# A change to a kernel

A Trainium2 kernel in raw Bass. Each change is traced through the code before it is run; then its result is given, and at the end why.

## The inputs

From the reference program:

~~~python
kernel_name = 'mk_recurrent_d1_jaxref_r8_5d26f3'
~~~

The reference program's inputs, by name, type and shape:

~~~text
L0_attn_input_states: float32 [1, 1024, 512]
L0_attn_in_proj_w: float32 [18560, 512]
L0_attn_conv_w: float32 [10240, 1, 4]
L0_attn_conv_b: float32 [10240]
L0_attn_dt_bias: float32 [128]
L0_attn_A_log: float32 [128]
L0_attn_D: float32 [128]
L0_attn_norm_w: float32 [8192]
L0_attn_out_w: float32 [512, 8192]
L0_ffn_W_base: float32 [512, 512]
L0_ffn_b_base: float32 [512]
L0_ffn_W_router: float32 [8, 512]
L0_ffn_A: float32 [8, 16, 512]
L0_ffn_B: float32 [8, 512, 16]
~~~

## The kernel

This version passes the check below. Parts that the changes do not touch are left out, as marked.

~~~python
from contextlib import ExitStack
import concourse.bass as bass
from concourse import mybir
ALU = mybir.AluOpType
ACT = mybir.ActivationFunctionType
F32 = mybir.dt.float32
F32R = mybir.dt.float32r
U32 = mybir.dt.uint32
AX = mybir.AxisListType
P = 128
L = 1024
HID = 512
KT = HID // P
H, HP, N, G, K = 128, 64, 128, 8, 4
INTER = H * HP
CS = 128
NC = L // CS
HALF = L // 2
CH = HALF // CS
GH = H // G
NP = INTER // G // P
NT = 2 + 2 * NP
AHEAD = 3
EPS = 1e-5
E_, R_ = 8, 16
# ... lines 26 to 32 stand in the diff
        def sem(name):
            return ctx.enter_context(nc.semaphore(name))
        ps = ctx.enter_context(nc.psum_tensor("pro_ps", [P, 8, 512], F32))
        xin = sb("xin", [P, NC, HID])
        ident, mhalf = c["ident"], c["mhalf"]
# ... lines 38 to 41 left out
        wdt, wdth, wdtl = sb("wdt", [P, KT * P]), sb("wdth", [P, KT * P], F32R), sb("wdtl", [P, KT * P], F32R)
        RA = E_ * R_ + E_
        wra, wrah, wral = sb("wra", [P, KT * RA]), sb("wrah", [P, KT * RA], F32R), sb("wral", [P, KT * RA], F32R)
        wb, wbh, wbl = sb("wb", [P, KT * HID]), sb("wbh", [P, KT * HID], F32R), sb("wbl", [P, KT * HID], F32R)
        bt = sb("bt", [P, HID])
        bb = sb("bb", [P, HID])
        hpar = sb("hpar", [P, 2])
        eA = sb("eA", [P, 1])
# ... lines 50 to 67 stand in the diff
        s_const = sem("p_const")
        s_stat, s_ve, s_rstd, s_xn = sem("stat"), sem("ve_s"), sem("rstd_s"), sem("xn")
        s_hi, s_lo = sem("wsplit_hi"), sem("wsplit_lo")
        s_xh, s_xl = sem("xn_hi"), sem("xn_lo")
        s_fill = sem("p_fill")
        s_dv, s_da = sem("dt_dve"), sem("dt_act")
        s_T = sem("T_out")
# ... lines 75 to 90 stand in the diff
            sp.dma_start(xin[:, 0, :], d["x"][0]).then_inc(s_x[0], 16)
            sp.dma_start(wdt[:, :], d["wdt"]).then_inc(s_wd, 16)
            for m in range(1, NC):
                sp.dma_start(xin[:, m, :], d["x"][m]).then_inc(s_x[m], 16)
            sp.dma_start(hpar[:, :], d["hpar"]).then_inc(s_par, 16)
            sp.dma_start(wra[:, :], d["wra"]).then_inc(s_wr, 16)
            sp.dma_start(wb[:, :], d["wb"]).then_inc(s_wb, 16)
            sp.dma_start(bt[:, :], d["bt"]).then_inc(s_bt, 16)
            sp.dma_start(bb[:, :], d["bb"].broadcast_to([P, HID])).then_inc(s_bt, 16)
            for n in range(AHEAD):
                if n >= 2:
# ... lines 102 to 119 stand in the diff
            pool.wait_ge(s_const, 1)
            pool.affine_select(out=ident[:, :], in_=ident[:, :], compare_op=ALU.not_equal, fill=1.0, base=0,
                               pattern=[[-1, P]], channel_multiplier=1).then_inc(s_const, 1)
            pool.memset(mhalf[:, :], -0.5).then_inc(s_const, 1)
# ... lines 124 to 140 left out
            pool.memset(c["tri"][:, :], 1.0).then_inc(s_const, 1)
            pool.memset(c["ones"][:, :], 1.0).then_inc(s_const, 1)
            pool.tensor_tensor(pick[:, :], ident[:, 0:GH], ident[:, GH:2 * GH], ALU.add).then_inc(s_const, 1)
            pool.wait_ge(s_const, 16)
# ... lines 145 to 212 stand in the diff
                act.wait_ge(loaded, 16)
# ... lines 214 to 224 stand in the diff
            act.wait_ge(s_par, 16)
            act.activation(eA[:, :], hpar[:, 1:2], ACT.Exp).then_inc(s_da, 1)
# ... lines 227 to 256 stand in the diff
            def link(ins):
                chain[0] += 1
                ins.then_inc(s_dv, 1)
                dve.wait_ge(s_dv, chain[0])
            for b in range(2):
# ... lines 262 to 268 left out
                dve.tensor_scalar(ve[:, hb], mv[:, hb, 1], EPS, None, ALU.add).then_inc(s_ve, 1)
            for m in range(NC):
# ... lines 271 to 297 stand in the diff
            def route(ins):
                nr[0] += 1
                ins.then_inc(s_rt, 1)
# ... lines 301 to 307 stand in the diff
            route(dve.tensor_tensor(msk[:, :, :], experts, per_token(mif[:, :, 0:1]), ALU.is_equal))
            route(dve.tensor_tensor(tmp[:, :, :], experts, per_token(mif[:, :, 1:2]), ALU.is_equal))
# ... lines 310 to 312 left out
            route(dve.tensor_reduce(sm[:, :], ex[:, :, :], AX.X, ALU.add))
            route(dve.reciprocal(rs[:, :], sm[:, :]))
# ... lines 315 to 328 stand in the diff
            dve.wait_ge(s_stat, 2 * NC + 2)
            dve.scalar_tensor_tensor(dt[:, :], v[:, :], 0.0, rr[:, :], ALU.max, ALU.add).then_inc(s_stat, 1)
# ... lines 331 to 333 left out
            dve.wait_ge(s_const, 5)
            link(dve.tensor_tensor_scan(cum[:, :], reset[:, :], w1[:, :], 0.0, ALU.mult, ALU.add))
# ... lines 336 to 375 stand in the diff
            per[name], early[name] = per_group, before
# ... lines 377 to 384 stand in the diff
        sT = sb("sTg", [P, 3, NC, GH])
        cdec = sb("cdecg", [P, NC, GH])
        cg = sb("cg", [P, L], F32R)
        raw = sb("raw", [P, K - 1 + L])
# ... lines 389 to 410 stand in the diff
        OW_POOL = 4
        cpar_in, cpar_half = sem("cpar_in", 16), sem("cpar_half", 1)
        cpar_b_in, cpar_b_half = sem("cpar_b_in", 16), sem("cpar_b_half", 1)
        wraw_in = [sem(f"wraw_in{i}", 16 * NT // 2, 16 * ((AHEAD + 1 - i) // 2)) for i in range(2)]
# ... lines 415 to 421 left out
        scores, s_out = sem("scores", 2), sem("scores_out", 2)
# ... lines 423 to 430 stand in the diff
        gated, squared, sq_added = sem("gated", 2 * NP), sem("squared", 2 * NP), sem("sq_added", 2 * NP)
# ... lines 432 to 435 left out
        const, const_dve = sem("const"), sem("const_dve")
# ... lines 437 to 439 left out
        def need(eng, event, g, k, back=0):
            s, name = event
            n = per[name]
            k -= back * n + early[name]
            if isinstance(g, int):
                if g * n + k > 0:
                    eng.wait_ge(s, g * n + k)
            elif n + k > 0:
                eng.wait_ge(s, g * n + k)
        def did(ins, event):
            ins.then_inc(event[0], 1)
        def sl(h):
            return slice(h * HALF, (h + 1) * HALF)
        def bank(b):
# ... lines 454 to 460 stand in the diff
        def ow_low(p):
            return ow_r[:, p, :]
        def g_high(m):
            if m % 4 == 0:
                return gh[:, :]
            if m % 4 == 1:
                return sc_r[:, :]
# ... lines 468 to 486 stand in the diff
                sp.dma_start(cdec[:, :, :], d["cdec"][:, bass.ds(g * GH, GH)].unsqueeze(0)
                             .broadcast_to([P, NC, GH])).then_inc(sc_in[0], 16)
                for s in range(2):
                    sp.dma_start(cg[s * GH:(s + 1) * GH, :].bitcast(F32), d["hl"][s, bass.ds(g * GH, GH), :])\
                        .then_inc(sc_in[0], 16)
                sp.dma_start(dn[:, :, :], d["dn"][g]).then_inc(dn_in[0], 16)
                load_w(g, 5)
                need(sp, conv, g, 3)
                sp.dma_start(cpar_b[:, :], d["cpar_b"][g + 1]).then_inc(cpar_b_in[0], 16)
                need(sp, out_made, g, 0)
                sp.dma_start(ow[:, :, :], d["owt"][g]).then_inc(ow_in[0], 16)
# ... lines 498 to 507 stand in the diff
                    need(sp, x_turned, G, 0)
                if m >= 2:
                    sp.wait_ge(fin_add[0], m - 1)
                sp.dma_start(xc[:, 0, sl(m % 2)], d["g2"][m]).then_inc(fin_in[m % 2][0], 16)
# ... lines 512 to 516 left out
            sp.dma_start(d["out"][NC - 1], th[:, sl((NC - 1) % 2)]).then_inc(fin_st[(NC - 1) % 2][0], 16)
            for i in range(2):
                sp.wait_ge(fin_st[i][0], 16 * NC // 2)
# ... lines 520 to 526 stand in the diff
                need(pool, w_hi, g, n + 1)
                did(pool.tensor_tensor(wl[:, n % 3, :], wraw[:, n % 2, :], wh[:, n % 3, :], ALU.subtract), w_lo)
# ... lines 529 to 558 left out
            def group(g, first):
                if not first:
                    gate(g, NP - 1, 1, 1)
                if not first:
                    add_sq(g, NP - 1, 0, 1)
                    add_sq(g, NP - 1, 1, 1)
                low(g, 3)
                low(g, 4)
                if not first:
                    norm(g, 1)
                low(g, 5)
                need(pool, sc_in, g, 64)
                for p in range(NP):
                    xdl_(g, p, 0)
                    if p:
                        gate(g, p - 1, 1)
                    if 6 + 2 * p < NT + AHEAD:
                        low(g, 6 + 2 * p)
                    xdl_(g, p, 1)
                    if p:
                        add_sq(g, p - 1, 0)
                        add_sq(g, p - 1, 1)
                    if 7 + 2 * p < NT + AHEAD:
                        low(g, 7 + 2 * p)
                    if p == NP - 1:
                        low_out(g, 0)
                        low_out(g, 1)
                    gate(g, p, 0)
                for i in range(2, OW_POOL):
                    low_out(g, i)
# ... lines 589 to 602 left out
        def _(pe):
            def project(g, n, h):
# ... lines 605 to 612 left out
                for k in range(KT):
                    for wt, xt in split_terms(wh, wl, xnh, xnl):
                        mm = pe.matmul(bank(h), wt[:, n % 3, k * P:(k + 1) * P], xt[:, k, sl(h)],
                                       start=i == 0, stop=i == 3 * KT - 1)
                        i += 1
# ... lines 618 to 624 stand in the diff
            def output(g, m, back):
# ... lines 626 to 654 left out
            def turn_x(g, p, h):
# ... lines 656 to 660 left out
                for c in range(CH):
# ... lines 662 to 678 stand in the diff
                    need(pe, s_out, g, 2)
# ... lines 680 to 686 left out
            def intra(g, p, h, back=0):
# ... lines 688 to 692 left out
                for c in range(CH):
                    for a in range(2):
                        mm = pe.matmul(bank(6)[a * HP:(a + 1) * HP, chunk(c)],
# ... lines 696 to 698 left out
            def inter(g, p, h, back=0):
# ... lines 700 to 708 stand in the diff
# ... lines 709 to 731 left out
                for p in range(NP):
# ... lines 733 to 735 left out
                    if p:
                        intra(g, p - 1, 1)
# ... lines 738 to 744 stand in the diff
                    spread_(g, p, 1, 1)
# ... lines 746 to 752 stand in the diff
# ... lines 753 to 764 left out
        def _(act):
# ... lines 766 to 777 left out
            def tanh(g, t):
                need(act, conv, g, 3 * t + 3)
                did(act.activation(th[:, :], acc[:, :], ACT.Tanh), tanh_x)
            def tanh_gate(g, p, h):
                need(act, projected, g, 2 * (3 + 2 * p) + h + 1)
# ... lines 783 to 800 stand in the diff
                did(act.activation(sqb[:, h, :], gT[:, p, sl(h)], ACT.Square), squared)
# ... lines 802 to 830 left out
            def group(g, first):
# ... lines 832 to 862 left out
                for p in range(NP):
                    more = p + 1 < NP
                    if 6 + 2 * p < NT + AHEAD:
# ... lines 866 to 872 stand in the diff
# ... lines 873 to 878 left out
# ... lines 879 to 885 stand in the diff
# ... lines 886 to 899 left out
        def _(dve):
# ... lines 901 to 944 left out
            def carry(g, p, h):
# ... lines 946 to 948 left out
# ... lines 949 to 961 stand in the diff
                        n += 1
            def decayed_scores(g, p, h, a):
                need(dve, decay, g, 4 * p + 2 * h + a + 1)
# ... lines 965 to 979 stand in the diff
                did(dve.tensor_tensor(ow_low(p), ow[:, p, :], ow_high(p), ALU.subtract), ow_lo_dve)
# ... lines 981 to 997 left out
            def group(g, first):
# ... lines 999 to 1033 left out
                for p in range(NP):
# ... lines 1035 to 1048 left out
                    if more:
                        silu(g, 3 + p)
                        silu_gate(g, p + 1, 0)
# ... lines 1052 to 1058 stand in the diff
            low_g(G, 0, 1)
# ... lines 1060 to 1073 left out
def build(nc, d):
    d["hl"] = nc.dram_tensor("cum_parts", (2, H, L), F32).ap()
    d["sT"] = nc.dram_tensor("token_scalars", (G, P, 3 * NC * GH), F32).ap()
    d["cdec"] = nc.dram_tensor("chunk_decays", (NC, H), F32).ap()
    d["g2"] = nc.dram_tensor("ffn_factor", (NC, P, HID), F32).ap()
    with ExitStack() as ctx:
        xnh = ctx.enter_context(nc.sbuf_tensor("xnT_hi", [P, KT, L], F32R))
# ... lines 1081 to 1095 stand in the diff
        return w.reshape(-1, P, KT, P).transpose(0, 3, 2, 1)
# ... lines 1097 to 1103 left out
    gt, xt, bt, ct = (tiles(t) for t in (gate, xs, b, c))
    pairs = np.stack([xt.reshape(G, NP, P, KT, P), gt.reshape(G, NP, P, KT, P)], 2).reshape(G, 2 * NP, P, KT, P)
    wt = np.concatenate([bt[:, None], ct[:, None], pairs], 1).reshape(G * NT, P, KT * P)
    wt = np.concatenate([wt, np.zeros((AHEAD, P, KT * P), w.dtype)])
# ... lines 1108 to 1114 left out
    dn = np.stack([dcol, a["L0_attn_norm_w"].reshape(G, NP, P)], 1).transpose(0, 3, 1, 2)
# ... lines 1116 to 1137 left out
~~~

## The check

Each version is built for the chip and then run in the instruction-level simulator with its race detector on. The run must end, and the outputs must be finite and agree with the reference within bounds. A version can fail by a data race, a semaphore race, a deadlock, NaN or inf, wrong values, a read of memory that it has not written, or a refusal by the build. The simulator fills memory that was never written with NaN and refuses most reads of bytes that still belong to an earlier tile. The race detector takes semaphore waits and drains, with what follows from them, as order. Queue order serves between TensorE's matmuls and transposes, except in the row-tile case below; on another engine it does not order a compute instruction's write after an earlier compute instruction's read, whatever the distance. It also counts as data races, when nothing orders them, two engines on one PSUM bank and 32-partition quadrant, reads included; two matmuls from different row tiles of one tiling mode into one bank and quadrant; and two Pool instructions in which different Q7 cores both read or both write the same 16 partitions, the cores being counted from each operand's start partition. A wait on an engine's compute instruction covers its earlier compute instructions. Most reads of SBUF or PSUM bytes last written under another tensor's name are refused, padding included.

## Change 1, to the kernel above

~~~diff
--- before.py
+++ after.py
@@ -26,7 +26,11 @@
 LORA_SCALE = 2.0
 def split_terms(hi, lo, xhi, xlo):
     return ((hi, xhi), (hi, xlo), (lo, xhi))
-def prologue(nc, d, xnh, xnl, c, w):
+def two_types(nc, ctx, name, shape):
+    place = -(-nc.sbuf_base // 32) * 32
+    plain = ctx.enter_context(nc.sbuf_tensor(name, shape, F32))
+    return plain, nc.alloc_sbuf_tensor_at(name + "_r", shape, F32R, offset=place)
+def prologue(nc, d, xnh, xnl, c, w, stored):
     with ExitStack() as ctx:
         def sb(name, shape, dt=F32):
             return ctx.enter_context(nc.sbuf_tensor(name, shape, dt))
@@ -50,18 +54,26 @@
         reset = sb("reset", [P, L])
         v, u, w1, lnw, d1, e0, rr = (sb(n, [P, L]) for n in ("dv", "du", "dw", "dln", "dd", "de", "dr"))
         dt, cum = sb("dt", [P, L]), sb("cum", [P, L])
-        chi, clo = sb("chi", [P, L], F32R), sb("clo", [P, L], F32R)
-        cdec = sb("cdecp", [P, NC])
-        sT = sb("sT", [P, G, 3, NC, GH])
+        place = [c["late"]]
+        def late(name, shape, dt=F32):
+            t = nc.alloc_sbuf_tensor_at(name, shape, dt, offset=place[0])
+            n = 4
+            for s in shape[1:]:
+                n *= s
+            place[0] += n
+            return t
+        chi, clo = late("chi", [P, L], F32R), late("clo", [P, L], F32R)
+        cdec = late("cdecp", [P, NC])
+        sT = late("sT", [P, G, 3, NC, GH])
+        ff = late("ff", [P, NC, HID])
+        hwT, th = late("hwT", [P, L]), late("fth", [P, 2, HID])
+        hr = sb("hr", [P, NC, RA])
         hs = sb("hs", [P, NC, E_ * R_])
-        hwT = sb("hwT", [P, L])
-        lg, mx, ex, msk, tmp = (sb(n, [P, NC, E_]) for n in ("lg", "mx", "ex", "msk", "tmp8"))
+        mx, ex, msk, tmp = (sb(n, [P, NC, E_]) for n in ("mx", "ex", "msk", "tmp8"))
         mi = sb("mi", [P, NC, E_], U32)
         mif = sb("mif", [P, NC, E_])
         iot = sb("iot", [P, E_])
         sm, rs = sb("sm", [P, NC]), sb("rsm", [P, NC])
-        th = sb("fth", [P, 2, HID])
-        ff = sb("ff", [P, NC, HID])
         pick = sb("pick", [P, GH])
         s_x = [sem(f"x_loaded{m}") for m in range(NC)]
         s_wd, s_wr, s_wb, s_par, s_bt = (sem(n) for n in ("wdt_in", "wra_in", "wb_in", "par_in", "bt_in"))
@@ -75,16 +87,26 @@
         s_ra, s_rt, s_rx = sem("ra_out"), sem("route"), sem("route_exp")
         s_hw = sem("hwT_out")
         s_ff, s_th, s_f2 = sem("ff_sum"), sem("ff_tanh"), sem("ff_done")
-        s_st = sem("p_store")
-        s_base = sem("ffn_base")
         s_aw, s_ah, s_al = [sem("ahead_in0"), sem("ahead_in1")], sem("ahead_hi"), sem("ahead_lo")
         block = ctx.enter_context(nc.Block())
-        FX, FD, FR, FF, FT, FH, FL = 0, 8, 10, 18, 26, 32, 34
-        def bank(f):
-            return ps[:, f % 8, :]
+        order = ([("x", m, m) for m in range(NC)]
+                 + [("dt", h, h) for h in range(2)]
+                 + [("router", m, (m + 2) % 8) for m in range(NC)]
+                 + [("base", m, m + 2) for m in range(6)]
+                 + [("hT", f, f) for f in range(2)]
+                 + [("ffn", m, m + 2) for m in range(6)]
+                 + [("T", 0, 0), ("T", 1, 1)]
+                 + [("base", 6, 2), ("ffn", 6, 2), ("T", 2, 0), ("T", 3, 1)]
+                 + [("base", 7, 3), ("ffn", 7, 3), ("T", 4, 0), ("T", 5, 1)])
+        number = {(kind, i): n for n, (kind, i, _) in enumerate(order)}
+        bank_of = {(kind, i): b for kind, i, b in order}
+        def bank(kind, i):
+            return ps[:, bank_of[kind, i], :]
+        def made(eng, kind, i):
+            eng.wait_ge(s_fill, number[kind, i] + 1)
         def lo_part(dve, m):
             dve.wait_ge(s_xh, m + 1)
-            dve.tensor_tensor(xnl[:, :, m * P:(m + 1) * P], bank(FX + m).rearrange("p (k t) -> p k t", k=KT),
+            dve.tensor_tensor(xnl[:, :, m * P:(m + 1) * P], bank("x", m).rearrange("p (k t) -> p k t", k=KT),
                               xnh[:, :, m * P:(m + 1) * P], ALU.subtract).then_inc(s_xl, 1)
         @block.sync
         def _(sp):
@@ -102,18 +124,17 @@
                     sp.wait_ge(s_al, n - 1)
                 sp.dma_start(w[0][:, n % 2, :], d["wt"][n]).then_inc(s_aw[n % 2], 16)
             sp.wait_ge(s_da, 4)
-            sp.dma_start(d["hl"][0], chi[:, :].bitcast(F32)).then_inc(s_st, 16)
+            sp.dma_start(d["hl"][0], chi[:, :].bitcast(F32)).then_inc(stored, 16)
             sp.wait_ge(s_dv, 14)
-            sp.dma_start(d["hl"][1], clo[:, :].bitcast(F32)).then_inc(s_st, 16)
+            sp.dma_start(d["hl"][1], clo[:, :].bitcast(F32)).then_inc(stored, 16)
             sp.wait_ge(s_da, 6)
-            sp.dma_start(d["cdec"].rearrange("c h -> h c"), cdec[:, :], allow_slow_non_contiguous=True).then_inc(s_st, 16)
+            sp.dma_start(d["cdec"].rearrange("c h -> h c"), cdec[:, :], allow_slow_non_contiguous=True).then_inc(stored, 16)
             sp.wait_ge(s_T, 6)
             sp.dma_start(d["sT"].rearrange("g p a -> p g a"),
-                         sT[:, :, :, :, :].rearrange("p g a c h -> p g (a c h)")).then_inc(s_st, 16)
+                         sT[:, :, :, :, :].rearrange("p g a c h -> p g (a c h)")).then_inc(stored, 16)
             for m in range(NC):
                 sp.wait_ge(s_f2, m + 1)
-                sp.dma_start(d["g2"][m], ff[:, m, :]).then_inc(s_st, 16)
-            sp.wait_ge(s_st, 16 * (4 + NC))
+                sp.dma_start(d["g2"][m], ff[:, m, :]).then_inc(stored, 16)
         @block.gpsimd
         def _(pool):
             pool.memset(ident[:, :], 0.0).then_inc(s_const, 1)
@@ -145,68 +166,69 @@
             pool.affine_select(out=c["tri"][:, :], in_=c["tri"][:, :], compare_op=ALU.is_ge, fill=0.0, base=0,
                                pattern=[[1, P]], channel_multiplier=-1).then_inc(s_const, 1)
             pool.tensor_copy(c["one_head"][:, :], pick[:, :]).then_inc(s_const, 1)
-            pool.tensor_copy(c["two_heads"][:, :, :].rearrange("p n (a q) -> p (n a) q", a=2),
-                             pick[:, :].unsqueeze(2).broadcast_to([P, GH, HP])).then_inc(s_const, 1)
         @block.tensor
         def _(pe):
-            pe.wait_ge(s_const, 2)
-            for m in range(NC):
+            def three(out, terms):
+                for i, (wt, xt) in enumerate(terms):
+                    mm = pe.matmul(out, wt, xt, start=i == 0, stop=i == 3 * KT - 1)
+                return mm
+            def turn(out, srcs):
+                for c, src in enumerate(srcs):
+                    mm = pe.transpose(out[:, c * P:(c + 1) * P], src, ident[:, :])
+                return mm
+            def x_(m):
+                if m == 0:
+                    pe.wait_ge(s_const, 2)
                 pe.wait_ge(s_xn, m + 1)
-                for k in range(KT):
-                    mm = pe.transpose(bank(FX + m)[:, k * P:(k + 1) * P], xin[:, m, k * P:(k + 1) * P], ident[:, :])
-                mm.then_inc(s_fill, 1)
-            pe.wait_ge(s_lo, 1)
-            pe.wait_ge(s_xl, NC)
-            for h in range(2):
-                i = 0
-                for k in range(KT):
-                    for wt, xt in split_terms(wdth, wdtl, xnh, xnl):
-                        mm = pe.matmul(bank(FD + h), wt[:, k * P:(k + 1) * P], xt[:, k, h * HALF:(h + 1) * HALF],
-                                       start=i == 0, stop=i == 3 * KT - 1)
-                        i += 1
-                mm.then_inc(s_fill, 1)
-            pe.wait_ge(s_lo, 2)
-            for m in range(NC):
+                return turn(bank("x", m), [xin[:, m, k * P:(k + 1) * P] for k in range(KT)])
+            def dt_(h):
+                if h == 0:
+                    pe.wait_ge(s_lo, 1)
+                    pe.wait_ge(s_xl, NC)
+                return three(bank("dt", h), [(wt[:, k * P:(k + 1) * P], xt[:, k, h * HALF:(h + 1) * HALF])
+                                             for k in range(KT) for wt, xt in split_terms(wdth, wdtl, xnh, xnl)])
+            def router_(m):
+                if m == 0:
+                    pe.wait_ge(s_lo, 2)
                 if m == 6:
                     pe.wait_ge(s_dv, 4)
-                i = 0
-                for k in range(KT):
-                    for wt, xt in split_terms(wrah, wral, xnh, xnl):
-                        mm = pe.matmul(bank(FR + m)[:, 0:RA], xt[:, k, m * P:(m + 1) * P],
-                                       wt[:, k * RA:(k + 1) * RA], start=i == 0, stop=i == 3 * KT - 1)
-                        i += 1
-                mm.then_inc(s_fill, 1)
-            pe.wait_ge(s_lo, 3)
-            for m in range(NC):
-                pe.wait_ge(s_ra, 2 * (m + 1))
-                i = 0
-                for k in range(KT):
-                    for wt, xt in split_terms(wbh, wbl, xnh, xnl):
-                        mm = pe.matmul(bank(FF + m), xt[:, k, m * P:(m + 1) * P], wt[:, k * HID:(k + 1) * HID],
-                                       start=i == 0, stop=i == 3 * KT - 1)
-                        i += 1
-                mm.then_inc(s_fill, 1)
-            pe.wait_ge(s_dv, 16)
-            pe.wait_ge(s_da, 5)
-            for f in range(6):
-                src = (rr, dt, d1)[f // 2]
-                pe.wait_ge(s_base, f + 1)
-                for c in range(CH):
-                    cc = (f % 2) * CH + c
-                    mm = pe.transpose(bank(FT + f)[:, c * P:(c + 1) * P], src[:, cc * P:(cc + 1) * P], ident[:, :])
-                mm.then_inc(s_fill, 1)
-            pe.wait_ge(s_rt, 11 + 2 * NC)
-            for f in range(2):
-                pe.wait_ge(s_base, 6 + f + 1)
-                for c in range(CH):
-                    mm = pe.transpose(bank(FH + f)[:, c * P:(c + 1) * P], hs[:, f * CH + c, :], ident[:, :])
-                mm.then_inc(s_fill, 1)
-            pe.wait_ge(s_T, 6)
-            pe.wait_ge(s_hw, 2)
-            pe.wait_ge(s_bt, 32)
-            for m in range(NC):
-                pe.matmul(bank(FL + m), hwT[:, m * P:(m + 1) * P], bt[:, :], start=True, stop=True)\
-                    .then_inc(s_fill, 1)
+                return three(bank("router", m)[:, 0:RA], [(xt[:, k, m * P:(m + 1) * P], wt[:, k * RA:(k + 1) * RA])
+                                                          for k in range(KT)
+                                                          for wt, xt in split_terms(wrah, wral, xnh, xnl)])
+            def base_(m):
+                if m == 0:
+                    pe.wait_ge(s_lo, 3)
+                if m < 6:
+                    pe.wait_ge(s_ra, m + 1)
+                else:
+                    pe.wait_ge(s_ff, m - 5)
+                for i, (k, wt, xt) in enumerate((k, wt, xt) for k in range(KT)
+                                                for wt, xt in split_terms(wbh, wbl, xnh, xnl)):
+                    mm = pe.matmul(bank("base", m), xt[:, k, m * P:(m + 1) * P], wt[:, k * HID:(k + 1) * HID],
+                                   start=i == 0, stop=False)
+                return mm
+            def hT_(f):
+                if f == 0:
+                    pe.wait_ge(s_rt, 11 + 2 * NC)
+                    pe.wait_ge(s_ra, NC)
+                return turn(bank("hT", f), [hs[:, f * CH + c, :] for c in range(CH)])
+            def ffn_(m):
+                if m == 0:
+                    pe.wait_ge(s_hw, 2)
+                    pe.wait_ge(s_bt, 32)
+                return pe.matmul(bank("ffn", m), hwT[:, m * P:(m + 1) * P], bt[:, :], start=False, stop=True)
+            def T_(f):
+                if f == 0:
+                    pe.wait_ge(s_dv, 16)
+                    pe.wait_ge(s_da, 5)
+                    pe.wait_ge(s_hw, 2)
+                if f >= 2:
+                    pe.wait_ge(s_T, f - 1)
+                return turn(bank("T", f), [(cum, dt, d1)[f // 2][:, cc * P:(cc + 1) * P]
+                                           for cc in range((f % 2) * CH, (f % 2 + 1) * CH)])
+            steps = {"x": x_, "dt": dt_, "router": router_, "base": base_, "hT": hT_, "ffn": ffn_, "T": T_}
+            for kind, i, _ in order:
+                steps[kind](i).then_inc(s_fill, 1)
         @block.scalar
         def _(act):
             def hi(n, dst, src, loaded):
@@ -214,11 +236,16 @@
                 act.copy(dst[:, :], src[:, :]).then_inc(s_hi, 1)
             hi(0, wdth, wdt, s_wd)
             for m in range(NC):
-                act.wait_ge(s_fill, m + 1)
+                made(act, "x", m)
                 act.copy(xnh[:, :, m * P:(m + 1) * P],
-                         bank(FX + m).rearrange("p (k t) -> p k t", k=KT)).then_inc(s_xh, 1)
+                         bank("x", m).rearrange("p (k t) -> p k t", k=KT)).then_inc(s_xh, 1)
             hi(1, wrah, wra, s_wr)
             hi(2, wbh, wb, s_wb)
+            def tanh(m):
+                act.wait_ge(s_ff, m + 1)
+                if m >= 2:
+                    act.wait_ge(s_f2, m - 1)
+                act.activation(th[:, m % 2, :], ff[:, m, :], ACT.Tanh, scale=0.5).then_inc(s_th, 1)
             def ahead(n):
                 act.wait_ge(s_aw[n % 2], 16 * (n // 2 + 1))
                 act.copy(w[1][:, n, :], w[0][:, n % 2, :]).then_inc(s_ah, 1)
@@ -227,30 +254,26 @@
             act.wait_ge(s_dv, 4)
             act.activation(u[:, :], u[:, :], ACT.Exp, scale=-1.0).then_inc(s_da, 1)
             for m in range(NC):
-                act.wait_ge(s_fill, FR + m + 1)
-                act.wait_ge(s_ra, 2 * m + 1)
-                act.copy(hs[:, m, :], bank(FR + m)[:, 0:E_ * R_]).then_inc(s_ra, 1)
+                made(act, "router", m)
+                act.copy(hr[:, m, :], bank("router", m)[:, 0:RA]).then_inc(s_ra, 1)
                 if m == 3:
                     act.wait_ge(s_dv, 5)
                     act.activation(lnw[:, :], w1[:, :], ACT.Ln).then_inc(s_da, 1)
             act.wait_ge(s_rt, 2 * NC + 1)
             act.activation(ex[:, :, :], ex[:, :, :], ACT.Exp).then_inc(s_rx, 1)
+            for n in range(AHEAD):
+                ahead(n)
+            for f in range(2):
+                made(act, "hT", f)
+                act.copy(hwT[:, f * HALF:(f + 1) * HALF], bank("hT", f)).then_inc(s_hw, 1)
             act.wait_ge(s_dv, 13)
             act.copy(chi[:, :], cum[:, :]).then_inc(s_da, 1)
-            act.wait_ge(s_dv, 17)
+            act.wait_ge(s_dv, 16)
             act.activation(d1[:, :], d1[:, :], ACT.Exp).then_inc(s_da, 1)
             act.activation(cdec[:, :], cum[:, :].rearrange("p (c t) -> p c t", t=CS)[:, :, CS - 1], ACT.Exp)\
                 .then_inc(s_da, 1)
-            for f in range(2):
-                act.wait_ge(s_fill, FH + f + 1)
-                act.copy(hwT[:, f * HALF:(f + 1) * HALF], bank(FH + f)).then_inc(s_hw, 1)
-            for n in range(AHEAD):
-                ahead(n)
             for m in range(NC):
-                act.wait_ge(s_ff, m + 1)
-                if m >= 2:
-                    act.wait_ge(s_f2, m - 1)
-                act.activation(th[:, m % 2, :], ff[:, m, :], ACT.Tanh, scale=0.5).then_inc(s_th, 1)
+                tanh(m)
         @block.vector
         def _(dve):
             chain = [0]
@@ -271,27 +294,26 @@
                 dve.wait_ge(s_rstd, 1 + 2 * m // NC)
                 dve.tensor_scalar(xin[:, m, :], xin[:, m, :], mv[:, m, 0:1], rstd[:, m:m + 1],
                                   ALU.subtract, ALU.mult).then_inc(s_xn, 1)
-                if m:
-                    lo_part(dve, m - 1)
-            lo_part(dve, NC - 1)
+            for m in range(NC):
+                lo_part(dve, m)
             dve.wait_ge(s_par, 16)
             for h in range(2):
                 sl = slice(h * HALF, (h + 1) * HALF)
-                dve.wait_ge(s_fill, FD + h + 1)
-                link(dve.tensor_scalar(v[:, sl], bank(FD + h), hpar[:, 0:1], None, ALU.add))
+                made(dve, "dt", h)
+                link(dve.tensor_scalar(v[:, sl], bank("dt", h), hpar[:, 0:1], None, ALU.add))
                 link(dve.scalar_tensor_tensor(u[:, sl], v[:, sl], -1.0, v[:, sl], ALU.mult, ALU.max))
             dve.wait_ge(s_da, 2)
             link(dve.tensor_scalar(w1[:, :], u[:, :], 1.0, None, ALU.add))
             link(dve.tensor_scalar(d1[:, :], w1[:, :], 1.0, None, ALU.subtract))
             link(dve.tensor_scalar(e0[:, :], d1[:, :], 0.0, None, ALU.is_equal))
+            link(dve.tensor_tensor(d1[:, :], d1[:, :], e0[:, :], ALU.add))
+            link(dve.reciprocal(rr[:, :], d1[:, :]))
+            lg = hr[:, :, E_ * R_:RA]
             for m in range(NC):
-                dve.wait_ge(s_fill, FR + m + 1)
-                if m:
-                    dve.wait_ge(s_ra, 2 * m)
-                dve.tensor_copy(lg[:, m, :], bank(FR + m)[:, E_ * R_:RA]).then_inc(s_ra, 1)
-                dve.wait_ge(s_ra, 2 * m + 1)
+                dve.wait_ge(s_ra, m + 1)
                 dve.max(mx[:, m, :], lg[:, m, :]).then_inc(s_rt, 1)
-                dve.wait_ge(s_rt, 2 * m + 1)
+            for m in range(NC):
+                dve.wait_ge(s_rt, m + 1)
                 dve.max_index(mi[:, m, :], mx[:, m, :], lg[:, m, :]).then_inc(s_rt, 1)
             dve.wait_ge(s_rt, 2 * NC)
             nr = [2 * NC]
@@ -301,7 +323,7 @@
                 dve.wait_ge(s_rt, nr[0])
             def per_token(x):
                 return x.broadcast_to([P, NC, E_])
-            route(dve.tensor_tensor(ex[:, :, :], lg[:, :, :], per_token(mx[:, :, 0:1]), ALU.subtract))
+            route(dve.tensor_tensor(ex[:, :, :], lg, per_token(mx[:, :, 0:1]), ALU.subtract))
             route(dve.tensor_copy(mif[:, :, :], mi[:, :, :]))
             dve.wait_ge(s_const, 13)
             experts = iot[:, :].unsqueeze(1).broadcast_to([P, NC, E_])
@@ -315,14 +337,13 @@
             route(dve.tensor_scalar(rs[:, :], rs[:, :], LORA_SCALE, None, ALU.mult))
             route(dve.tensor_tensor(ex[:, :, :], ex[:, :, :],
                                     rs[:, :].unsqueeze(2).broadcast_to([P, NC, E_]), ALU.mult))
-            dve.wait_ge(s_ra, 2 * NC)
-            hv = hs[:, :, :].rearrange("p m (e r) -> p (m e) r", r=R_)
-            route(dve.tensor_tensor(hv, hv, ex[:, :, :].rearrange("p m e -> p (m e)").unsqueeze(2)
-                                    .broadcast_to([P, NC * E_, R_]), ALU.mult))
+            for m in range(NC):
+                i = dve.tensor_tensor(hs[:, m, :].rearrange("p (e r) -> p e r", r=R_),
+                                      hr[:, m, 0:E_ * R_].rearrange("p (e r) -> p e r", r=R_),
+                                      ex[:, m, :].unsqueeze(2).broadcast_to([P, E_, R_]), ALU.mult)
+            route(i)
             dve.wait_ge(s_da, 3)
             link(dve.tensor_tensor(lnw[:, :], lnw[:, :], e0[:, :], ALU.add))
-            link(dve.tensor_tensor(d1[:, :], d1[:, :], e0[:, :], ALU.add))
-            link(dve.reciprocal(rr[:, :], d1[:, :]))
             dve.tensor_tensor(lnw[:, :], lnw[:, :], u[:, :], ALU.mult).then_inc(s_stat, 1)
             dve.wait_ge(s_stat, 2 * NC + 1)
             dve.tensor_tensor(rr[:, :], rr[:, :], lnw[:, :], ALU.mult).then_inc(s_stat, 1)
@@ -336,40 +357,40 @@
             dve.wait_ge(s_da, 4)
             link(dve.tensor_tensor(clo[:, :], cum[:, :], chi[:, :], ALU.subtract))
             link(dve.tensor_tensor(cum[:, :], chi[:, :], clo[:, :], ALU.add))
-            link(dve.tensor_copy(rr[:, :], cum[:, :]))
             cc = cum[:, :].rearrange("p (c t) -> p c t", t=CS)
             link(dve.tensor_tensor(d1[:, :].rearrange("p (c t) -> p c t", t=CS),
                                    cc[:, :, CS - 1:CS].broadcast_to([P, NC, CS]), cc, ALU.subtract))
-            for m in range(NC):
-                dve.wait_ge(s_fill, FF + m + 1)
-                if m == 0:
-                    dve.wait_ge(s_bt, 32)
-                dve.tensor_tensor(ff[:, m, :], bank(FF + m), bb[:, :], ALU.add).then_inc(s_base, 1)
-            for f in range(6):
-                dve.wait_ge(s_fill, FT + f + 1)
+            def take_T(f):
+                made(dve, "T", f)
                 q, c0 = f // 2, (f % 2) * CH
                 for c in range(CH):
                     i = dve.tensor_copy(sT[:, :, q, c0 + c, :],
-                                        bank(FT + f)[:, c * P:(c + 1) * P].rearrange("p (g h) -> p g h", h=GH))
+                                        bank("T", f)[:, c * P:(c + 1) * P].rearrange("p (g h) -> p g h", h=GH))
                 i.then_inc(s_T, 1)
+            def take_ffn(m):
+                made(dve, "ffn", m)
+                dve.tensor_tensor(ff[:, m, :], bank("ffn", m), bb[:, :], ALU.add).then_inc(s_ff, 1)
             def factor(m):
                 dve.wait_ge(s_th, m + 1)
                 dve.scalar_tensor_tensor(ff[:, m, :], th[:, m % 2, :], 1.0, ff[:, m, :],
                                          ALU.add, ALU.mult).then_inc(s_f2, 1)
-            for m in range(NC):
-                dve.wait_ge(s_fill, FL + m + 1)
-                dve.tensor_tensor(ff[:, m, :], bank(FL + m), ff[:, m, :], ALU.add).then_inc(s_ff, 1)
+            dve.wait_ge(s_bt, 32)
+            for m in range(6):
+                take_ffn(m)
                 if m:
                     factor(m - 1)
+            for m in range(6, NC):
+                take_T(2 * m - 12)
+                take_T(2 * m - 11)
+                take_ffn(m)
+                factor(m - 1)
+            take_T(4)
+            take_T(5)
             factor(NC - 1)
-def mixer(nc, d, xnh, xnl, c, w):
+def mixer(nc, d, xnh, xnl, c, w, stored):
     with ExitStack() as ctx:
         def sb(name, shape, dt=F32):
             return ctx.enter_context(nc.sbuf_tensor(name, shape, dt))
-        def two_types(name, shape):
-            place = -(-nc.sbuf_base // 32) * 32
-            plain = sb(name, shape)
-            return plain, nc.alloc_sbuf_tensor_at(name + "_r", shape, F32R, offset=place)
         per, early = {}, {}
         def sem(name, per_group=0, before=0):
             s = ctx.enter_context(nc.semaphore(name))
@@ -377,8 +398,8 @@
             return s, name
         ps = ctx.enter_context(nc.psum_tensor("ps", [P, 8, 512], F32))
         wraw, wh, wl = w
-        ident, tri, ones, mhalf, one_head, two_heads = (
-            c[n] for n in ("ident", "tri", "ones", "mhalf", "one_head", "two_heads"))
+        (gT, gT_r), (ow, ow_r) = c["gT"], c["ow"]
+        ident, tri, ones, mhalf, one_head = (c[n] for n in ("ident", "tri", "ones", "mhalf", "one_head"))
         cpar_b = sb("cpar_b", [P, K + 1])
         cpar = sb("cpar", [P, NP + 1, K + 1])
         dn = sb("dn", [P, 2, NP])
@@ -389,22 +410,20 @@
         acc = sb("acc", [P, L])
         th = sb("th", [P, L])
         xc = sb("xc", [P, 2, L])
-        zb, zb_r = two_types("zb", [P, 2, L])
+        zb, zb_r = two_types(nc, ctx, "zb", [P, 2, L])
         xdt = sb("xdt", [P, L])
         ct = sb("ct", [P, L])
-        btok, btok_r = two_types("btok", [P, L])
-        xdl, xdl_r = two_types("xdl", [P, L])
-        prev = sb("prev", [P, NC, P])
-        lm, lm_r = two_types("lm", [P, 4, HALF])
-        sc, sc_r = two_types("sc", [P, L])
-        e2, e2_r = two_types("e2", [P, 2, HALF])
-        y, y_r = two_types("y", [P, 2, HALF])
+        btok, btok_r = two_types(nc, ctx, "btok", [P, L])
+        xdl, xdl_r = two_types(nc, ctx, "xdl", [P, L])
+        prev = sb("prev", [P, NC - 1, P])
+        lm, lm_r = two_types(nc, ctx, "lm", [P, 4, HALF])
+        sc, sc_r = two_types(nc, ctx, "sc", [P, L])
+        e2, e2_r = two_types(nc, ctx, "e2", [P, 2, HALF])
+        y, y_r = two_types(nc, ctx, "y", [P, 2, HALF])
         sqb = sb("sqb", [P, 2, HALF])
         sqa = sb("sqa", [P, L])
         varS = sb("varS", [P, NC])
         rs = sb("rs", [P, NC])
-        gT, gT_r = two_types("gT", [P, NP, L])
-        ow, ow_r = two_types("ow", [P, NP, HID])
         oacc = sb("oacc", [P, NC, HID])
         gh = sb("gh", [P, NP * P], F32R)
         OW_ORDER = (2, 3, 4, 5, 6, 7, 0, 1)
@@ -423,8 +442,8 @@
         b_turned, b_out = sem("b_turned", 2), sem("b_out", 2)
         x_turned, xdt_done, xdl_done = sem("x_turned", 2 * NP), sem("xdt_done", 2 * NP), sem("xdl_done", 2 * NP)
         chunk_states, state_step = sem("chunk_states", 2 * NP), sem("state_step", 13 * NP)
-        spread, lag = sem("spread", 6 * NP), sem("lag", 4 * NP)
-        decay, e_done = sem("decay", 4 * NP), sem("e_done", 2 * NP)
+        spread, lag = sem("spread", 4 * NP), sem("lag", 4 * NP)
+        decay, e_done = sem("decay", 4 * NP), sem("e_done", 4 * NP)
         m_done = sem("m_done", 4 * NP)
         y_intra, y_inter = sem("y_intra", 2 * NP), sem("y_inter", 2 * NP)
         inter_scaled, y_sum, y_done = sem("inter_scaled", 2 * NP), sem("y_sum", 2 * NP), sem("y_done", 2 * NP)
@@ -454,7 +473,6 @@
             return ps[:, b, :]
         def chunk(c):
             return slice(c * CS, (c + 1) * CS)
-        SPREAD = {(0, 0): 0, (0, 1): 1, (0, "E"): 2, (1, 0): 3, (1, 1): 4, (1, "E"): 5}
         OUT_BANKS = (2, 3, 6, 7)
         def ow_high(p):
             return lm_r[:, p, :] if p < 2 else (zb_r[:, 0, sl(p % 2)], xdl_r[:, sl(p % 2)], btok_r[:, sl(p % 2)])[p // 2 - 1]
@@ -468,19 +486,22 @@
             return (e2_r if m % 4 == 2 else y_r)[:, :, :].rearrange("p h t -> p (h t)")
         def g_low(p, m):
             return gT_r[:, p, chunk(m)]
-        def spread_bank(p, h, a):
-            return 4 + (6 * p + SPREAD[h, a]) % 2
+        def spread_bank(a):
+            return 4 + a
         block = ctx.enter_context(nc.Block())
         @block.sync
         def _(sp):
             def load_w(g, n):
                 need(sp, w_lo, g, n - 1)
                 sp.dma_start(wraw[:, n % 2, :], d["wt"][g * NT + n]).then_inc(wraw_in[n % 2][0], 16)
-            def group(g):
+            def group(g, first):
                 need(sp, conv, g, 0)
                 sp.dma_start(cpar[:, :, :], d["cpar"][g]).then_inc(cpar_in[0], 16)
                 load_w(g, 3)
                 load_w(g, 4)
+                if first:
+                    sp.wait_ge(const[0], 3)
+                    sp.wait_ge(stored, 16 * (4 + NC))
                 need(sp, y_done, g, 0)
                 sp.dma_start(sT[:, :, :, :], d["sT"][g].rearrange("p (a c h) -> p a c h", a=3, c=NC))\
                     .then_inc(sc_in[0], 16)
@@ -498,10 +519,9 @@
                 for n in range(6, NT + AHEAD):
                     load_w(g, n)
             sp.dma_start(cpar_b[:, :], d["cpar_b"][0]).then_inc(cpar_b_in[0], 16)
-            sp.wait_ge(const[0], 4)
-            group(0)
+            group(0, True)
             with sp.Fori(1, G) as g:
-                group(g)
+                group(g, False)
             for m in range(NC):
                 if m == 0:
                     need(sp, y_done, G, 0)
@@ -520,7 +540,6 @@
         @block.gpsimd
         def _(pool):
             pool.memset(raw[:, 0:K - 1], 0.0).then_inc(const[0], 1)
-            pool.memset(prev[:, 0, :], 0.0).then_inc(const[0], 1)
             pool.memset(cg[:, :].bitcast(F32), 0.0).then_inc(const[0], 1)
             pool.memset(oacc[:, :, :], 0.0).then_inc(const[0], 1)
             def low(g, n):
@@ -618,7 +637,7 @@
                 did(mm, projected)
             def variance(g, back):
                 need(pe, sq_added, g, 2 * NP, back)
-                need(pe, lag, g, 4 * NP, back)
+                need(pe, e_done, g, 4 * NP, back)
                 for m in range(NC):
                     mm = pe.matmul(bank(4)[:, m:m + 1], sqa[:, chunk(m)], ones[:, :], start=True, stop=True)
                 did(mm, var_made)
@@ -662,17 +681,12 @@
                     mm = pe.transpose(bank(2)[:, chunk(c)], xc[:, p % 2, chunk(h * CH + c)], ident[:, :])
                 did(mm, x_turned)
             def spread_(g, p, h, a):
-                k = SPREAD[h, a]
-                event, n = ((lag, 4 * p), (e_done, 2 * p), (lag, 4 * p + 1), (lag, 4 * p + 2),
-                            (e_done, 2 * p + 1), (lag, 4 * p + 3))[k]
-                need(pe, event, g, n)
-                if p == 0 and k == 0:
+                need(pe, e_done, g, 4 * p + 2 * h + a - 1)
+                if (p, h, a) == (0, 0, 0):
                     need(pe, var_out, g, 0)
                     need(pe, sc_in, g, 64)
-                sel = two_heads[:, p, :] if a == "E" else \
-                    one_head[:, 2 * p + a:2 * p + a + 1].broadcast_to([P, P])
-                out = bank(spread_bank(p, h, a))
-                did(pe.matmul(out, sel, cg[:, sl(h)], start=True, stop=True), spread)
+                did(pe.matmul(bank(spread_bank(a)), one_head[:, 2 * p + a:2 * p + a + 1].broadcast_to([P, P]),
+                              cg[:, sl(h)], start=True, stop=True), spread)
             def states(g, p, h):
                 need(pe, xdl_done, g, 2 * p + h + 1)
                 if (p, h) == (0, 0):
@@ -700,9 +714,9 @@
                 need(pe, state_step, g, 13 * p + (13 if h else 5), back)
                 if (p, h) != (0, 0):
                     need(pe, inter_scaled, g, 2 * p + h, back)
-                for c in range(CH):
+                for c in range(0 if h else 1, CH):
                     cc = h * CH + c
-                    mm = pe.matmul(bank(7)[:, chunk(c)], prev[:, cc, :], ct[:, chunk(cc)], start=True, stop=True)
+                    mm = pe.matmul(bank(7)[:, chunk(c)], prev[:, cc - 1, :], ct[:, chunk(cc)], start=True, stop=True)
                 did(mm, y_inter)
             def group(g, first):
                 if first:
@@ -738,7 +752,6 @@
                         inter(g, p - 1, 1)
                     turn_x(g, p, 0)
                     project(g, 4 + 2 * p, 0)
-                    spread_(g, p, 0, "E")
                     spread_(g, p, 1, 0)
                     turn_x(g, p, 1)
                     states(g, p, 0)
@@ -746,7 +759,6 @@
                     project(g, 4 + 2 * p, 1)
                     states(g, p, 1)
                     intra(g, p, 0)
-                    spread_(g, p, 1, "E")
                     if more:
                         project(g, 5 + 2 * p, 0)
                     inter(g, p, 0)
@@ -783,18 +795,18 @@
                 need(act, gated, g, 2 * p + h - 3)
                 did(act.activation(zb[:, p % 2, sl(h)], bank(h), ACT.Tanh, scale=0.5), tanh_z)
             def decays(g, p, h, a):
-                need(act, spread, g, 6 * p + SPREAD[h, a] + 1)
+                need(act, spread, g, 4 * p + 2 * h + a + 1)
                 need(act, y_intra, g, 2 * p + h - 1)
+                cum = bank(spread_bank(a))
                 for c in range(CH):
-                    i = act.activation(lm[:, 2 * h + a, chunk(c)], bank(spread_bank(p, h, a))[:, chunk(c)], ACT.Relu,
+                    i = act.activation(lm[:, 2 * h + a, chunk(c)], cum[:, chunk(c)], ACT.Relu,
                                        bias=sT[:, 0, h * CH + c, 2 * p + a:2 * p + a + 1], scale=-1.0)
                 did(i, lag)
+                need(act, inter_scaled, g, 2 * p + h - 1)
+                rows = slice(a * HP, (a + 1) * HP)
+                did(act.activation(e2[rows, h, :], cum[rows, :], ACT.Exp), e_done)
                 need(act, lag, g, 4 * p + 2 * h + a + 1)
                 did(act.activation(lm[:, 2 * h + a, :], lm[:, 2 * h + a, :], ACT.Exp, scale=-1.0), decay)
-            def decay_rows(g, p, h):
-                need(act, spread, g, 6 * p + SPREAD[h, "E"] + 1)
-                need(act, inter_scaled, g, 2 * p + h - 1)
-                did(act.activation(e2[:, h, :], bank(spread_bank(p, h, "E")), ACT.Exp), e_done)
             def square(g, p, h, back=0):
                 need(act, gated, g, 2 * p + h + 1, back)
                 need(act, sq_added, g, 2 * p + h - 1, back)
@@ -866,7 +878,6 @@
                         high(g, 6 + 2 * p)
                     decays(g, p, 0, 0)
                     decays(g, p, 0, 1)
-                    decay_rows(g, p, 0)
                     decays(g, p, 1, 0)
                     if p:
                         square(g, p - 1, 0)
@@ -879,7 +890,6 @@
                     take(g, 3 + p, 4 + 2 * p, 1)
                     if 7 + 2 * p < NT + AHEAD:
                         high(g, 7 + 2 * p)
-                    decay_rows(g, p, 1)
                     scale_out(g, p)
                     if more:
                         tanh(g, 3 + p)
@@ -949,13 +959,13 @@
                 for c in range(CH - h):
                     cc = h * CH + c
                     if cc == 0:
-                        did(dve.tensor_copy(prev[:, 1, :], bank(3)[:, chunk(0)]), state_step)
+                        did(dve.tensor_copy(prev[:, 0, :], bank(3)[:, chunk(0)]), state_step)
                         n += 1
                         continue
                     need(dve, state_step, g, n)
                     for a in range(2):
                         w = slice(a * HP, (a + 1) * HP)
-                        did(dve.scalar_tensor_tensor(prev[:, cc + 1, w], prev[:, cc, w],
+                        did(dve.scalar_tensor_tensor(prev[:, cc, w], prev[:, cc - 1, w],
                                                      cdec[:, cc, 2 * p + a:2 * p + a + 1],
                                                      bank(3)[:, c * CS + a * HP:c * CS + (a + 1) * HP],
                                                      ALU.mult, ALU.add), state_step)
@@ -965,15 +975,19 @@
                 did(dve.tensor_tensor(lm[:, 2 * h + a, :], lm[:, 2 * h + a, :], sc[:, sl(h)], ALU.mult), m_done)
             def combine(g, p, h, back=0):
                 need(dve, y_inter, g, 2 * p + h + 1, back)
-                need(dve, e_done, g, 2 * p + h + 1, back)
+                need(dve, e_done, g, 4 * p + 2 * h + 2, back)
                 need(dve, gated, g, 2 * p + h - 1, back)
-                did(dve.tensor_tensor(y[:, h, :], bank(7), e2[:, h, :], ALU.mult), inter_scaled)
+                old = slice(0 if h else CS, HALF)
+                did(dve.tensor_tensor(y[:, h, old], bank(7)[:, old], e2[:, h, old], ALU.mult), inter_scaled)
+                need(dve, y_intra, g, 2 * p + h + 1, back)
+                if h == 0:
+                    dve.scalar_tensor_tensor(y[:, h, 0:CS], xc[:, p % 2, 0:CS], dn[:, 0, p:p + 1], bank(6)[:, 0:CS],
+                                             ALU.mult, ALU.add)
                 need(dve, inter_scaled, g, 2 * p + h + 1, back)
-                need(dve, y_intra, g, 2 * p + h + 1, back)
-                did(dve.tensor_tensor(y[:, h, :], bank(6), y[:, h, :], ALU.add), y_sum)
+                did(dve.tensor_tensor(y[:, h, old], bank(6)[:, old], y[:, h, old], ALU.add), y_sum)
                 need(dve, y_sum, g, 2 * p + h + 1, back)
-                did(dve.scalar_tensor_tensor(y[:, h, :], xc[:, p % 2, sl(h)], dn[:, 0, p:p + 1], y[:, h, :],
-                                             ALU.mult, ALU.add), y_done)
+                did(dve.scalar_tensor_tensor(y[:, h, old], xc[:, p % 2, h * HALF + old.start:(h + 1) * HALF],
+                                             dn[:, 0, p:p + 1], y[:, h, old], ALU.mult, ALU.add), y_done)
             def low_out(g, i):
                 p = OW_ORDER[i]
                 need(dve, ow_hi, g, i + 1)
@@ -1052,7 +1066,7 @@
                         silu_gate(g, p + 1, 1)
                 for i in range(OW_POOL, NP):
                     low_out(g, i)
-            dve.wait_ge(const[0], 4)
+            dve.wait_ge(const[0], 3)
             group(0, True)
             with dve.Fori(1, G) as g:
                 group(g, False)
@@ -1081,15 +1095,18 @@
         xnl = ctx.enter_context(nc.sbuf_tensor("xnT_lo", [P, KT, L], F32R))
         def sb(name, shape, dt=F32):
             return ctx.enter_context(nc.sbuf_tensor(name, shape, dt))
+        late = -(-nc.sbuf_base // 32) * 32
+        gT, ow = two_types(nc, ctx, "gT", [P, NP, L]), two_types(nc, ctx, "ow", [P, NP, HID])
         w = sb("wraw", [P, 2, KT * P]), sb("wh", [P, 3, KT * P], F32R), sb("wl", [P, 3, KT * P], F32R)
-        c = {"ident": sb("ident", [P, P]),
+        c = {"late": late, "gT": gT, "ow": ow,
+             "ident": sb("ident", [P, P]),
              "tri": sb("tri", [P, P]),
              "ones": sb("ones", [P, 1]),
              "mhalf": sb("mhalf", [P, NC]),
-             "one_head": sb("one_head", [P, GH], F32R),
-             "two_heads": sb("two_heads", [P, NP, P], F32R)}
-        prologue(nc, d, xnh, xnl, c, w)
-        mixer(nc, d, xnh, xnl, c, w)
+             "one_head": sb("one_head", [P, GH], F32R)}
+        stored = ctx.enter_context(nc.semaphore("scratch_stored"))
+        prologue(nc, d, xnh, xnl, c, w, stored)
+        mixer(nc, d, xnh, xnl, c, w, stored)
 def lay_out(a):
     import numpy as np
     def tiles(w):
~~~

### Trace

1. Hunks in order.
 - `two_types` becomes global; `prologue` and `mixer` take `stored`.
 - `late(...)` places chi, clo, cdecp, sT, ff, hwT, fth at `c["late"]`; `hr` is added, `lg` becomes a view of it.
 - The PSUM schedule becomes `order`, with `made`; `s_st` and `s_base` go.
 - SP stores increment `stored`; the end wait leaves the prologue.
 - PE steps are rewritten; ffn accumulates on base.
 - ACT copies the router bank to `hr`; hT copies and `ahead` move.
 - DVE: max/max_index loops, hs product, d1/rr links moved, `take_T`/`take_ffn`.
 - Mixer: gT/ow come from `build`; `prev` has NC-1 slots; two_heads and its "E" spreads go; `e_done` becomes 4*NP, `spread` 4*NP; const drops to 3.
 - `inter`, `carry` and `combine` skip chunk 0's old state.
 - `build` allocates gT and ow ahead of w.

2. Sizes: NP = 8192/8/128 = 8, GH = 16, CH = 4, NT = 18. Late bytes: 4096+4096+32+12288+16384+4096+8192 = 49184. gT is 32768 and ow 16384, together 49152. That would overrun by 32 bytes, so the terms need checking.

3. Correction to step 2: sT is G·3·NC·GH·4 = 8·3·8·16·4 = 12288, ff is 16384, hwT 4096, and fth is 2·512·4 = 4096, not 8192. The sum is 4096+4096+32+12288+16384+4096+4096 = 45088, below 49152. Every offset stays a multiple of 32.

4. Does the prologue still fit? xnh/xnl 32768, gT/ow 49152, w 16384, ident/tri and small constants about 1152, xin 16384, wdt trio 6144, wra trio 6528, wb trio 24576, bt/bb 4096, reset 4096, seven L rows 28672, dt/cum 8192, hr 4352, hs 4096, router arrays about 1536, other small ones about 300. The total is near 208430 bytes, against roughly 208 KiB = 212992 usable by the Trainium skill's SBUF page. About 4.5 KB remains; lines 38 to 41 are left out, and normalization statistics such as `mv`, `ve`, `rstd` need a few hundred bytes. The mixer shrinks by two_heads and one prev slot.

5. Can stores still be reading when the mixer writes? In-flight stores read chi, clo, cdec, sT, ff only, all inside gT/ow. SP executes `sp.wait_ge(stored, 16 * (4 + NC))`: 2+1+1+8 = 12 stores, 192, the full total. The sT load follows, then `sc_in` 64. Pool has `need(pool, sc_in, g, 64)` before any `gate`, the gT writer; the ow load is SP's own, later. DRAM hl, cdec and sT are read after the same wait. gT and ow are written before their reads.

6. PSUM banks in the prologue. dt 0/1 reuse x banks after `s_xl` 8. Router 6 and 7 on banks 0 and 1 follow `s_dv` 4. base m on bank m+2 follows `s_ra` m+1, its router copy. hT follows `s_ra` 8. T0 follows `s_hw` 2; T2 waits `s_T` 1, T5 waits 4. base 6 on bank 2 waits `s_ff` 1, base 7 waits 2. Each consumer is complete before its bank is rewritten.

7. Does `ffn_` with `start=False` add correctly? base m starts with `start=i == 0` across 128 partitions and 512 columns, setting all bits. Until ffn m nothing else writes that bank: hT and T use 0 and 1. The skill's PSUM page says a matmul without first_mm adds where bits are set, so the sum is base+lora; bb is added by `take_ffn`.

8. Counters. s_dv: four dt links, w1 5, d1 6, e0 7, d1 8, rr 9, lnw 10. The old order reaches 10 at rr too, so left-out links keep the scan at 13; clo 14, cum 15, d1 16. ACT's exp waits 16, SP's clo store 14. s_da is eA 1, u 2, Ln 3, chi 4, d1 5, cdec 6; PE waits 5 for T. s_rt: 8 maxes, 8 indices, then still eleven routes, 27. In the second loop `s_rt >= m+1` can only be max m, since all increments come from DVE in order.

9. Does the new order lock? ACT waits s_rt 17, does ahead, then hT. hT needs s_rt 27, all reachable with s_da at 3. DVE then waits s_da 4, which follows ACT's hT copies; PE gets there after base 0–5, needing only `s_ra` and `s_lo`. DVE reaches d1, then takes ffn 0–5; tanh 0 waits `s_ff` 1, factor 0 waits `s_th` 1, tanh 2 waits `s_f2` 1. DVE's tail T0,T1,ffn6,T2,T3,ffn7,T4,T5 matches PE's. No cycle appears.

10. `prev`: h=0 writes slots 0..3 in 1+2+2+2 = 7 steps, h=1 slots 4..6 in 6. `inter` h=0 reads 0..2 after 5 steps; h=1 reads 3..6 after 13. Slot 0 is written before it is read as `prev[:, cc - 1]`, so the zero memset is not missed. The WAR wait of `carry` is left out, and the slots map one to one onto the old.

11. `combine`, h=0: bank 7 columns 128..511 are written and `old` reads exactly these. The new first-chunk instruction reads xc and bank 6 (one PSUM operand) after `y_intra`, and writes y after `gated`. It has no increment, but `y_sum` and `y_done` come later on DVE, and a wait on them covers it.

12. Spread k = 4p+2h+a on bank 4+a needs e_done k-1, thus entry k-2, the previous user of that bank; lag precedes e_done on ACT. Variance waits 4*NP on bank 4, and spread (0,0,0) waits `var_out`. e2 rows 0–63 take head 2p, 64–127 head 2p+1, as bank 6 is laid out. `combine` waits 4p+2h+2, both halves.

13. e2 reuse: `decays(p,h)` waits inter_scaled 2p+h-1, combine(p-1,h). The write is earlier than before; could the former group's output still read e2_r? Its matmuls also read `lm_r[:, p, :]` through `ow_high`, and the same `decays` writes lm first behind the same spread wait, so e2 is covered by whatever covers lm.

14. Lock risk: ACT's `decays(p,1,0)` now stops for combine(p-1,1) before its decay. PE issues intra and inter (p-1,1) ahead of spread(p,1,0), and combine needs e_done 4p, already done. It locks if DVE asks for decay (p,1,0), or for anything that ACT issues behind it, before combine(p-1,1); those DVE lines are left out. Pool's gate(p-1,1) ahead of xdl(p,1) points to combine being early.

15. Const: three memsets remain; SP waits 3 before loading cg, DVE waits 3. Other const waits, if any, are left out.

16. Weighing: no fault is established. The riskiest new access is the overlay of stored buffers under gT, closed by `stored` at 192 ahead of `sc_in`; the residual risk is step 14's unseen order. The forecast is a pass.

Verdict before the run: it passes the check (chance of passing: 80 in 100).

### Result

The version passed the check.

## Why change 1 passed

A near version failed with a data race:

~~~text
RaceCondition: Single-core race (core 0)
READ(hs) without proper synchronization with prior op WRITE(hs) which is DVE instruction #70, but this READ is only synchronized with DVE instructions through #69.
Prior Instruction I-690 : DVE TensorTensor wait:S[route]>=26 out=[dt.float32@hs_set:[[1024, 128], [1, 128]]] in=[dt.float32@hr_set:[[1088, 128], [1, 128]], dt.float32@ex_set:[[64, 128], [1, 8], [0, 16]]] op=AluOpType.mult 
[cut]
~~~

From that version to this one (the hunks that bear on the fault; 8 others are left out):

~~~diff
--- before.py
+++ after.py
@@ -200,5 +210,5 @@
             def hT_(f):
                 if f == 0:
-                    pe.wait_ge(s_rt, 10 + 2 * NC)
+                    pe.wait_ge(s_rt, 11 + 2 * NC)
                     pe.wait_ge(s_ra, NC)
                 return turn(bank("hT", f), [hs[:, f * CH + c, :] for c in range(CH)])
~~~

Among the orderings that this change rewrites, the one that a run shows breaking is the PE read of `hs`. The product is now eight DVE instructions, one for each `m`, and only the last is routed: `route(i)`. After `2 * NC` = 16 increments for the maxes and indices, eleven routes follow, so that last product raises `s_rt` to 27. `pe.wait_ge(s_rt, 11 + 2 * NC)` waits for exactly 27, and a wait on an engine's compute instruction covers its earlier compute instructions (the check's rule), so all eight slices are ordered before the transposes.

The near version has `10 + 2 * NC` = 26. Its message names a product that itself carries `wait:S[route]>=26`, writes `hs` and is DVE #70, while the read is covered only through #69. Thus 26 is met by the preceding `ex` multiply. The read is likely the first `hT` transpose; its line is cut.

The printed hunk does not show whether the near version has the overlay under `gT` and `ow`. The 192 on `stored` orders its stores before the first mixer writes to `gT` and `ow`. That these lines are needed was not run.

On a chip. No chip run of this version is shown, and a pass in the simulator leaves that open.

The trace in hindsight. The forecast was right. Step 8 gave the deciding count, "still eleven routes, 27", and step 9 used it; neither tied 27 to the last of the eight `hs` writes. Two of the eleven routes sit in left-out lines, so the count leans on the old constant, which the message's 26 supports.

Step 2 is false: "12288+16384+4096+8192" and "overrun by 32 bytes". `fth` holds 2·512·4 = 4096 bytes and the total is 45088; step 3 corrects this. The other numbers recount correctly.

Steps 10, 13, 14 and 15 rested partly on left-out lines, and step 4 on an unlisted remainder. The pass settles step 14's deadlock doubt, the space doubt and the `e2` reuse for the checker.

To carry over. When one counted instruction becomes a loop whose last member alone increments, count the semaphore up to that member and check that the other engine's wait is at least that value, not the one before it.
